# A change to a kernel

A Trainium2 kernel in Tile for eight cores. Each change is traced through the code before it is run; then its result is given, and at the end why.

## The inputs

From the reference program:

~~~python
kernel_name = 'mk_seq_postln_d1_jaxref_r8_0fd8a5'
~~~

The reference program's inputs, by name, type and shape, before any split over the cores:

~~~text
L0_attn_x: bfloat16 [32, 256, 128]
L0_attn_Ws: bfloat16 [16, 128]
L0_attn_bs: bfloat16 [16]
L0_attn_Wi: bfloat16 [16, 128]
L0_attn_bi: bfloat16 [16]
L0_attn_Wo: bfloat16 [128, 16]
L0_attn_bo: bfloat16 [128]
L0_attn_Wg: bfloat16 [128, 128]
L0_attn_bg: bfloat16 [128]
L0_attn_ln_w: bfloat16 [128]
L0_attn_ln_b: bfloat16 [128]
L0_attn_A: bfloat16 [16, 16]
L0_ffn_gate_w: bfloat16 [8, 128]
L0_ffn_gate_b: bfloat16 [8]
L0_ffn_w1: bfloat16 [8, 128, 176]
L0_ffn_b1: bfloat16 [8, 176]
L0_ffn_w3: bfloat16 [8, 128, 176]
L0_ffn_b3: bfloat16 [8, 176]
L0_ffn_w2: bfloat16 [8, 176, 128]
L0_ffn_b2: bfloat16 [8, 128]
L0_ffn_sw1: bfloat16 [128, 176]
L0_ffn_sb1: bfloat16 [176]
L0_ffn_sw3: bfloat16 [128, 176]
L0_ffn_sb3: bfloat16 [176]
L0_ffn_sw2: bfloat16 [176, 128]
L0_ffn_sb2: bfloat16 [128]
~~~

## The kernel

This version passes the check below. Lines that stand in the diff are not repeated here, as marked.

~~~python
import numpy as np
# ... lines 2 to 32 stand in the diff
    out = outs[0]
    P = "L0_attn_"
# ... lines 35 to 41 stand in the diff
        tc.tile_pool(name="wk", bufs=1) as wk,
        tc.tile_pool(name="hb", bufs=3) as hb,
        tc.tile_pool(name="pa", bufs=6, space=bass.MemoryType.PSUM) as pa,
        tc.tile_pool(name="py", bufs=2, space=bass.MemoryType.PSUM) as py,
# ... lines 46 to 340 stand in the diff
~~~

## The check

Each version is built for the chip and then run in the instruction-level simulator with its race detector on. The run must end, and the outputs must be finite and agree with the reference within bounds. A version can fail by a data race, a semaphore race, a deadlock, NaN or inf, wrong values, a read of memory that it has not written, or a refusal by the build. The simulator fills memory that was never written with NaN and refuses most reads of bytes that still belong to an earlier tile. Tile gives a tile its slot at its first write; tiles of one tag take their slots in the order in which the code first writes them, while other ready work may be reordered; a deadlock over slots is found when the kernel is built.

## Change 1, to the kernel above

~~~diff
--- before.py
+++ after.py
@@ -2,31 +2,29 @@
 import ml_dtypes
 from concourse import mybir
 import concourse.bass as bass
+from concourse.libnrt import PhysicalAddress, get_dma_mask_from_physical, logical_to_physical_core_id
 F32 = mybir.dt.float32
 BF = mybir.dt.bfloat16
 I32 = mybir.dt.int32
 AF = mybir.ActivationFunctionType
 ALU = mybir.AluOpType
 AX = mybir.AxisListType
-N_JAC = 8
+ET = mybir.EngineType
+N_JAC = 6
 TOL = 0.004
 LN_EPS = 1e-5
+P2P = True
 def input_shard_spec():
     return {"L0_attn_x": (("core_a", "core_b", "hbm"), None, None)}
 def _consts():
-    ident = np.eye(128, dtype=np.float32)
-    irep = np.tile(np.eye(16, dtype=np.float32), (1, 8))
     r = np.arange(128)
     jr, jc = r[:, None] // 16, r[None, :] // 16
-    shift = (jc == jr + 1).astype(np.float32)
-    wrap = ((jr == 7) & (jc == 0)).astype(np.float32)
-    half = 0.5 * (r[:, None] // 16 == np.arange(8)[None, :]).astype(np.float32)
-    big = np.zeros((128, 128 + 128 + 128 + 128 + 8), np.float32)
-    big[:, 0:128] = ident
-    big[0:16, 128:256] = irep
-    big[:, 256:384] = shift
-    big[:, 384:512] = wrap
-    big[:, 512:520] = half
+    big = np.zeros((128, 516), np.float32)
+    big[:, 0:128] = np.eye(128)
+    big[0:16, 128:256] = np.tile(np.eye(16), (1, 8))
+    big[:, 256:384] = (jc == jr + 1)
+    big[:, 384:512] = (jr == 7) & (jc == 0)
+    big[:, 512:516] = 0.5 * ((r[:, None] // 16) % 4 == np.arange(4)[None, :])
     return big.astype(ml_dtypes.bfloat16)
 def kernel(tc, ins, outs):
     nc = tc.nc
@@ -35,7 +33,7 @@
     Q = "L0_ffn_"
     x = ins[P + "x"]
     cdram = nc.inline_tensor(_consts(), name="consts")
-    rwd = nc.dram_tensor("rw_dram", [8, 1024], BF)
+    idram = nc.inline_tensor(np.eye(128, dtype=np.float32), name="ident32")
     v, s, g, pe = nc.vector, nc.scalar, nc.gpsimd, nc.tensor
     with (
         tc.tile_pool(name="w", bufs=1) as wp,
@@ -46,295 +44,369 @@
     ):
         def psum(shape, dt=F32):
             return pa.tile(shape, dt, name="ps", tag="ps")
-        X = wk.tile([128, 8, 128], BF, name="X")
-        nc.sync.dma_start(out=X[:], in_=x[:, :, :].flatten().rearrange("(p j d) -> p j d", p=128, j=8))
-        C = wp.tile([128, 520], BF, name="C")
+        def row(ap):
+            return ap.rearrange("(o d) -> o d", o=1)
+        xv = x[:, :, :].flatten().rearrange("(t q a f) -> t a q f", t=2, a=2, f=512)
+        X = [wk.tile([128, 4, 128], BF, name=f"X{t}") for t in range(2)]
+        for a in range(2):
+            nc.sync.dma_start(out=X[0][64 * a:64 * a + 64, :, :].rearrange("q j d -> q (j d)"), in_=xv[0, a])
+        C = wp.tile([128, 516], BF, name="C")
         nc.scalar.dma_start(out=C[:], in_=cdram[:, :])
+        for a in range(2):
+            nc.scalar.dma_start(out=X[1][64 * a:64 * a + 64, :, :].rearrange("q j d -> q (j d)"), in_=xv[1, a])
         ident = C[:, 0:128]
         irep = C[0:16, 128:256]
+        warm = wp.tile([128, 1], F32, name="warm")
+        v.memset(warm[:], 0.0)
+        s.activation(warm[:], warm[:], AF.Silu)
         Wsi = wp.tile([16, 2, 128], BF, name="Wsi")
         nc.sync.dma_start(out=Wsi[:, 0, :], in_=ins[P + "Ws"][:, :])
         nc.sync.dma_start(out=Wsi[:, 1, :], in_=ins[P + "Wi"][:, :])
+        Vl = wp.tile([2, 128], BF, name="Vl")
+        nc.sync.dma_start(out=Vl[0:1, :], in_=row(ins[P + "ln_w"][:]))
+        nc.sync.dma_start(out=Vl[1:2, :], in_=row(ins[P + "ln_b"][:]))
+        A16 = wp.tile([16, 16], BF, name="A16")
+        nc.sync.dma_start(out=A16[:], in_=ins[P + "A"][:, :])
+        I32t = wp.tile([128, 128], F32, name="I32t")
+        nc.scalar.dma_start(out=I32t[:], in_=idram[:, :])
         bsi = wp.tile([16, 2], BF, name="bsi")
         nc.gpsimd.dma_start(out=bsi[:, 0:1], in_=ins[P + "bs"][:].rearrange("(p o) -> p o", o=1))
         nc.gpsimd.dma_start(out=bsi[:, 1:2], in_=ins[P + "bi"][:].rearrange("(p o) -> p o", o=1))
-        A16 = wp.tile([16, 16], BF, name="A16")
-        nc.sync.dma_start(out=A16[:], in_=ins[P + "A"][:, :])
-        V = wp.tile([32, 128], BF, name="V")
-        v.memset(V[:], 0.0)
-        nc.sync.dma_start(out=V[26:27, :], in_=ins[P + "ln_w"][:].rearrange("(o d) -> o d", o=1))
-        nc.sync.dma_start(out=V[27:28, :], in_=ins[P + "ln_b"][:].rearrange("(o d) -> o d", o=1))
+        Wg = wp.tile([128, 128], BF, name="Wg")
+        nc.sync.dma_start(out=Wg[:], in_=ins[P + "Wg"][:, :])
         Wo = wp.tile([128, 16], BF, name="Wo")
         nc.gpsimd.dma_start(out=Wo[:], in_=ins[P + "Wo"][:, :])
-        Wg = wp.tile([128, 128], BF, name="Wg")
-        nc.sync.dma_start(out=Wg[:], in_=ins[P + "Wg"][:, :])
         brow = wp.tile([1, 2, 128], BF, name="brow")
-        nc.gpsimd.dma_start(out=brow[:, 0, :], in_=ins[P + "bo"][:].rearrange("(o d) -> o d", o=1))
-        nc.gpsimd.dma_start(out=brow[:, 1, :], in_=ins[P + "bg"][:].rearrange("(o d) -> o d", o=1))
-        nc.sync.dma_start(out=V[0:11, :], in_=ins[Q + "b1"][:, :].flatten().rearrange("(c p) -> c p", p=128))
-        nc.sync.dma_start(out=V[11:22, :], in_=ins[Q + "b3"][:, :].flatten().rearrange("(c p) -> c p", p=128))
-        for r, nm in ((22, "sb1"), (24, "sb3")):
-            nc.sync.dma_start(out=V[r:r + 1, :], in_=ins[Q + nm][0:128].rearrange("(o d) -> o d", o=1))
-            nc.sync.dma_start(out=V[r + 1:r + 2, 0:48], in_=ins[Q + nm][128:176].rearrange("(o d) -> o d", o=1))
+        nc.gpsimd.dma_start(out=brow[:, 0, :], in_=row(ins[P + "bo"][:]))
+        nc.gpsimd.dma_start(out=brow[:, 1, :], in_=row(ins[P + "bg"][:]))
         gw = wp.tile([8, 128], BF, name="gw")
         nc.gpsimd.dma_start(out=gw[:], in_=ins[Q + "gate_w"][:, :])
         gb = wp.tile([128, 8], BF, name="gb")
         nc.gpsimd.dma_start(out=gb[:], in_=ins[Q + "gate_b"][:].partition_broadcast(128))
+        V = wp.tile([26, 128], BF, name="V")
+        v.memset(V[:], 0.0)
         w1 = wp.tile([128, 1584], BF, name="w1")
         w3 = wp.tile([128, 1584], BF, name="w3")
+        w2 = wp.tile([128, 13, 128], BF, name="w2")
         nc.sync.dma_start(out=w1[:, 1408:1584], in_=ins[Q + "sw1"][:, :])
         nc.sync.dma_start(out=w3[:, 1408:1584], in_=ins[Q + "sw3"][:, :])
+        nc.sync.dma_start(out=V[0:11, :], in_=ins[Q + "b1"][:, :].flatten().rearrange("(c p) -> c p", p=128))
+        nc.sync.dma_start(out=V[11:22, :], in_=ins[Q + "b3"][:, :].flatten().rearrange("(c p) -> c p", p=128))
+        for r, nm in ((22, "sb1"), (24, "sb3")):
+            nc.sync.dma_start(out=V[r:r + 1, :], in_=row(ins[Q + nm][0:128]))
+            nc.sync.dma_start(out=V[r + 1:r + 2, 0:48], in_=row(ins[Q + nm][128:176]))
+        nc.sync.dma_start(out=w2[:, 11, :], in_=ins[Q + "sw2"][0:128, :])
+        nc.sync.dma_start(out=w2[0:48, 12, :], in_=ins[Q + "sw2"][128:176, :])
         nc.sync.dma_start(out=w1[:, 0:1408].rearrange("d (e h) -> d e h", e=8), in_=ins[Q + "w1"][:, :, :].rearrange("e d h -> d e h"))
         nc.sync.dma_start(out=w3[:, 0:1408].rearrange("d (e h) -> d e h", e=8), in_=ins[Q + "w3"][:, :, :].rearrange("e d h -> d e h"))
-        w2 = wp.tile([128, 13, 128], BF, name="w2")
-        nc.sync.dma_start(out=w2[:, 11, :], in_=ins[Q + "sw2"][0:128, :])
-        nc.sync.dma_start(out=w2[0:48, 12, :], in_=ins[Q + "sw2"][128:176, :])
         nc.sync.dma_start(out=w2[:, 0:11, :], in_=ins[Q + "w2"][:, :, :].flatten().rearrange("(c p d) -> p c d", p=128, d=128))
-        b2 = wp.tile([8, 128], BF, name="b2")
-        nc.gpsimd.dma_start(out=b2[:], in_=ins[Q + "b2"][:, :])
-        sb2 = wp.tile([1, 128], BF, name="sb2")
-        nc.gpsimd.dma_start(out=sb2[:], in_=ins[Q + "sb2"][:].rearrange("(o d) -> o d", o=1))
+        b2s = wp.tile([9, 128], BF, name="b2s")
+        nc.gpsimd.dma_start(out=b2s[0:8, :], in_=ins[Q + "b2"][:, :])
+        nc.gpsimd.dma_start(out=b2s[8:9, :], in_=row(ins[Q + "sb2"][:]))
+        nhalf = wp.tile([128, 4], F32, name="nhalf")
+        g.memset(nhalf[:], -0.5)
         ones = wp.tile([1, 2, 128], BF, name="ones")
         g.memset(ones[:, 0, :], 1.0)
         g.memset(ones[:, 1, :], 0.5)
         onec = wp.tile([128, 1], F32, name="onec")
         g.memset(onec[:], 1.0)
-        nhalf = wp.tile([128, 8], F32, name="nhalf")
-        g.memset(nhalf[:], -0.5)
-        def ln_stats(nm, src, j0, nj):
-            st = wk.tile([128, nj, 6], F32, name=f"st{nm}{j0}")
-            for j in range(nj):
-                v.bn_stats(st[:, j, :], src(j0 + j))
-            sm = wk.tile([128, nj], F32, name=f"sm{nm}{j0}")
-            df = wk.tile([128, nj], F32, name=f"df{nm}{j0}")
-            q = wk.tile([128, nj], F32, name=f"q{nm}{j0}")
-            mu = wk.tile([128, nj], F32, name=f"mu{nm}{j0}")
-            rs = wk.tile([128, nj], F32, name=f"rs{nm}{j0}")
-            v.tensor_tensor(df[:], st[:, :, 1], st[:, :, 4], ALU.subtract)
-            v.tensor_tensor(q[:], st[:, :, 2], st[:, :, 5], ALU.add)
-            v.tensor_tensor(df[:], df[:], df[:], ALU.mult)
-            v.scalar_tensor_tensor(q[:], df[:], 32.0, q[:], ALU.mult, ALU.add)
-            v.tensor_scalar(q[:], q[:], 1.0 / 128, LN_EPS, ALU.mult, ALU.add)
-            g.tensor_tensor(rs[:], q[:], nhalf[:, 0:nj], ALU.pow)
-            v.tensor_tensor(sm[:], st[:, :, 1], st[:, :, 4], ALU.add)
-            v.tensor_scalar(mu[:], sm[:], 0.5, None, ALU.mult)
-            return mu, rs
-        def pe_copy(dst, src_ps, eng="s"):
-            (s.copy if eng == "s" else v.tensor_copy)(dst, src_ps)
+        T = [dict(), dict()]
+        for t in range(2):
+            d = T[t]
+            for nm, shp, dt in (
+                ("Xz", [128, 4, 128], F32), ("xnT", [128, 4, 128], BF), ("U", [128, 64], BF),
+                ("H0", [128, 64], BF), ("H1", [128, 64], BF), ("th", [128, 4, 128], BF),
+                ("Y", [128, 4, 128], F32), ("xf32", [128, 4, 128], F32), ("xf", [128, 4, 128], BF),
+                ("xfT", [128, 4, 128], BF), ("xfT32", [128, 4, 128], F32),
+                ("sc", [128, 4, 8], F32), ("bi", [128, 4, 14], F32), ("rep", [128, 4, 14], F32), ("top", [128, 4, 8], F32),
+                ("rw", [128, 4, 9], BF), ("rwT", [9, 4, 128], BF), ("sm1", [128, 4], F32), ("sm2", [128, 4], F32),
+                ("ex", [128, 4, 8], F32), ("rwB", [128, 11, 512], BF),
+            ):
+                d[nm] = wk.tile(shp, dt, name=f"{nm}_{t}")
+            g.memset(d["bi"][:, :, 8:14], -3.0e38)
+            g.memset(d["rw"][:, :, 8:9], 1.0)
+        def layernorm(nm, src, dst):
+            st = wk.tile([128, 4, 6], F32, name=f"st{nm}")
+            mv = wk.tile([128, 4, 2], F32, name=f"mv{nm}")
+            rs = wk.tile([128, 4], F32, name=f"rs{nm}")
+            ve = wk.tile([128, 4], F32, name=f"ve{nm}")
+            nm_ = wk.tile([128, 4], F32, name=f"nm{nm}")
+            for j in range(4):
+                v.bn_stats(st[:, j, :], src(j))
+            for j in range(4):
+                v.bn_aggr(mv[:, j, :], st[:, j, :])
+            v.tensor_scalar(ve[:], mv[:, :, 1], LN_EPS, None, ALU.add)
+            g.tensor_tensor(rs[:], ve[:], nhalf[:], ALU.pow)
+            v.scalar_tensor_tensor(nm_[:], mv[:, :, 0], -1.0, rs[:], ALU.mult, ALU.mult)
+            for j in range(4):
+                if j % 2 == 0:
+                    v.tensor_scalar(dst(j), src(j), mv[:, j, 0:1], rs[:, j:j + 1], ALU.subtract, ALU.mult)
+                else:
+                    s.activation(dst(j), src(j), AF.Identity, bias=nm_[:, j:j + 1], scale=rs[:, j:j + 1])
         Z = wp.tile([128, 240], BF, name="Z")
         g.memset(Z[:], 0.0)
-        pw = psum([128, 512])
-        pe.matmul(pw[:, 0:16], Wsi[:, 0, :], irep[:, 0:16], start=True, stop=False)
-        pe.matmul(pw[:, 0:16], Wsi[:, 1, :], irep[:, 0:16], start=False, stop=True)
-        v.tensor_copy(Z[:, 112:128], pw[:, 0:16])
         bu = wp.tile([128, 1], F32, name="bu")
-        pw = psum([128, 512])
-        pe.matmul(pw[:, 0:1], irep, bsi[:, 0:1], start=True, stop=False)
-        pe.matmul(pw[:, 0:1], irep, bsi[:, 1:2], start=False, stop=True)
-        v.tensor_copy(bu[:], pw[:, 0:1])
-        Arep = wp.tile([16, 8, 16], BF, name="Arep")
-        v.tensor_copy(Arep[:], A16[:].unsqueeze(1).to_broadcast([16, 8, 16]))
-        pw = psum([128, 512])
-        pe.matmul(pw[:, 0:128], Arep[:].rearrange("p a b -> p (a b)"), irep, start=True, stop=True)
         Ash = wp.tile([128, 2, 128], BF, name="Ash")
-        v.tensor_tensor(Ash[:, 0, :], pw[:, 0:128], C[:, 256:384], ALU.mult)
-        v.tensor_tensor(Ash[:, 1, :], pw[:, 0:128], C[:, 384:512], ALU.mult)
-        mu, rs = ln_stats("a", lambda j: X[:, j, :], 0, 8)
-        vec = wp.tile([128, 28], F32, name="vec")
-        Xz = wk.tile([128, 8, 128], BF, name="Xz")
-        for j in range(8):
-            v.tensor_scalar(Xz[:, j, :], X[:, j, :], mu[:, j:j + 1], rs[:, j:j + 1], ALU.subtract, ALU.mult)
-        pv = psum([128, 512], BF)
-        pe.transpose(pv[:, 0:32], V[:], ident[0:32, 0:32])
-        v.tensor_copy(vec[:], pv[:, 0:28])
-        xnT = wk.tile([128, 8, 128], BF, name="xnT")
-        for t in range(2):
-            pt = psum([128, 4, 128], BF)
-            for j in range(4):
-                pe.transpose(pt[:, j, :], Xz[:, 4 * t + j, :], ident)
-            if t == 0:
-                s.activation(xnT[:, 0:4, :], pt[:], AF.Identity, bias=vec[:, 27:28], scale=vec[:, 26:27])
-            else:
-                v.tensor_scalar(xnT[:, 4:8, :], pt[:], vec[:, 26:27], vec[:, 27:28], ALU.mult, ALU.add)
-        pu = psum([128, 128])
-        for j in range(8):
-            pe.matmul(pu[:], Z[:, 112 - 16 * j:240 - 16 * j], xnT[:, j, :], start=(j == 0), stop=(j == 7))
-        H = [wk.tile([128, 128], BF, name=f"H{i}") for i in range(2)]
-        U = wk.tile([128, 128], BF, name="U")
-        s.activation(H[0][:], pu[:], AF.Tanh, bias=bu[:])
-        v.tensor_scalar(U[:], pu[:], bu[:], None, ALU.add)
-        def jac_step(Hi, Ho):
-            ph = psum([128, 128])
-            pe.matmul(ph[:], ident, U[:], start=True, stop=False)
+        vl = wp.tile([128, 2], F32, name="vl")
+        def prep1():
+            pw = psum([128, 512])
+            pe.matmul(pw[:, 0:16], Wsi[:, 0, :], irep[:, 0:16], start=True, stop=False)
+            pe.matmul(pw[:, 0:16], Wsi[:, 1, :], irep[:, 0:16], start=False, stop=True)
+            v.tensor_copy(Z[:, 112:128], pw[:, 0:16])
+            pv = psum([128, 512], BF)
+            pe.transpose(pv[:, 0:2], Vl[:], ident[0:2, 0:2])
+            v.tensor_copy(vl[:], pv[:, 0:2])
+            pw = psum([128, 512])
+            pe.matmul(pw[:, 0:1], irep, bsi[:, 0:1], start=True, stop=False)
+            pe.matmul(pw[:, 0:1], irep, bsi[:, 1:2], start=False, stop=True)
+            v.tensor_copy(bu[:], pw[:, 0:1])
+            Arep = wp.tile([16, 8, 16], BF, name="Arep")
+            v.tensor_copy(Arep[:], A16[:].unsqueeze(1).to_broadcast([16, 8, 16]))
+            pw = psum([128, 512])
+            pe.matmul(pw[:, 0:128], Arep[:].rearrange("p a b -> p (a b)"), irep, start=True, stop=True)
+            v.tensor_tensor(Ash[:, 0, :], pw[:, 0:128], C[:, 256:384], ALU.mult)
+            v.tensor_tensor(Ash[:, 1, :], pw[:, 0:128], C[:, 384:512], ALU.mult)
+        WgT = wp.tile([128, 128], BF, name="WgT")
+        WoBD = wp.tile([128, 4, 128], BF, name="WoBD")
+        vec = wp.tile([128, 26], F32, name="vec")
+        gwT = wp.tile([128, 8], F32, name="gwT")
+        def prep2():
+            pg = psum([128, 128], BF)
+            pe.transpose(pg[:], Wg[:], ident)
+            v.tensor_copy(WgT[:], pg[:])
+            Worep = wp.tile([128, 8, 16], BF, name="Worep")
+            v.tensor_copy(Worep[:], Wo[:].unsqueeze(1).to_broadcast([128, 8, 16]))
+            pw = psum([128, 512])
+            pe.matmul(pw[:, 0:128], Worep[:].rearrange("p a b -> p (a b)"), ident, start=True, stop=True)
+            v.tensor_tensor(
+                WoBD[:], pw[:, 0:128].unsqueeze(1).to_broadcast([128, 4, 128]),
+                C[:, 512:516].unsqueeze(2).to_broadcast([128, 4, 128]), ALU.mult,
+            )
+        def prep3():
+            pw = psum([128, 512], BF)
+            pe.transpose(pw[:, 0:8], gw[:], ident[0:8, 0:8])
+            v.tensor_copy(gwT[:], pw[:, 0:8])
+            pv = psum([128, 512], BF)
+            pe.transpose(pv[:, 0:26], V[:], ident[0:26, 0:26])
+            v.tensor_copy(vec[:], pv[:, 0:26])
+        def pre(t):
+            d = T[t]
+            layernorm(f"a{t}", lambda j: X[t][:, j, :], lambda j: d["Xz"][:, j, :])
+            pt = psum([128, 4, 128])
+            for j in range(4):
+                pe.transpose(pt[:, j, :], d["Xz"][:, j, :], I32t[:])
+            v.tensor_scalar(d["xnT"][:, 0:2, :], pt[:, 0:2, :], vl[:, 0:1], vl[:, 1:2], ALU.mult, ALU.add)
+            s.activation(d["xnT"][:, 2:4, :], pt[:, 2:4, :], AF.Identity, bias=vl[:, 1:2], scale=vl[:, 0:1])
+            pu = psum([128, 64])
+            for j in range(4):
+                for a in range(2):
+                    jj = 4 * a + j
+                    pe.matmul(pu[:], Z[:, 112 - 16 * jj:240 - 16 * jj], d["xnT"][:, j, 64 * a:64 * a + 64],
+                              start=(j == 0 and a == 0), stop=(j == 3 and a == 1))
+            s.activation(d["H0"][:], pu[:], AF.Tanh, bias=bu[:])
+            v.tensor_scalar(d["U"][:], pu[:], bu[:], None, ALU.add)
+        def jac_step(t, k):
+            d = T[t]
+            Hi, Ho = d[f"H{k % 2}"], d[f"H{(k + 1) % 2}"]
+            ph = psum([128, 64])
+            pe.matmul(ph[:], ident, d["U"][:], start=True, stop=False)
             pe.matmul(ph[:], Ash[:, 0, :], Hi[:], start=False, stop=False)
             pe.matmul(
-                ph[:].rearrange("p (b c) -> p b c", b=4)[:, :, 1:32],
+                ph[:].rearrange("p (b c) -> p b c", b=2)[:, :, 1:32],
                 Ash[:, 1, :],
-                Hi[:].rearrange("p (b c) -> p b c", b=4)[:, :, 0:31],
+                Hi[:].rearrange("p (b c) -> p b c", b=2)[:, :, 0:31],
                 start=False, stop=True,
             )
             s.activation(Ho[:], ph[:], AF.Tanh)
+        bad = wk.tile([128, 2], F32, name="bad")
+        def check(t):
+            d = T[t]
+            dH = wk.tile([128, 64], BF, name=f"dH{t}")
+            v.tensor_tensor(dH[:], d["H0"][:], d["H1"][:], ALU.subtract)
+            mx = wk.tile([128, 1], F32, name=f"mx{t}")
+            v.tensor_reduce(mx[:], dH[:], AX.X, ALU.max, apply_absolute_value=True)
+            v.tensor_scalar(bad[:, t:t + 1], mx[:], TOL, None, ALU.is_gt)
+        def gate(t):
+            d = T[t]
+            pg = psum([128, 4, 128])
+            pe.matmul(pg[:], ones[:, 0, :], brow[:, 1, :].unsqueeze(1).to_broadcast([1, 4, 128]), start=True, stop=False)
+            for j in range(4):
+                pe.matmul(pg[:, j, :], d["xnT"][:, j, :], WgT[:], start=False, stop=(j == 3))
+            s.activation(d["th"][:], pg[:], AF.Tanh, scale=0.5)
+        def post(t, nm):
+            d = T[t]
+            po = psum([128, 4, 128])
+            pe.matmul(po[:], ones[:, 1, :], brow[:, 0, :].unsqueeze(1).to_broadcast([1, 4, 128]), start=True, stop=False)
+            for a in range(2):
+                pe.matmul(po[64 * a:64 * a + 64, :, :], d["H0"][64 * a:64 * a + 64, :], WoBD[64 * a:64 * a + 64, :, :],
+                          start=False, stop=(a == 1))
+            for k in range(2):
+                sl = slice(2 * k, 2 * k + 2)
+                v.scalar_tensor_tensor(d["Y"][:, sl, :], d["th"][:, sl, :], 1.0, po[:, sl, :], ALU.add, ALU.mult)
+                v.scalar_tensor_tensor(d["Y"][:, sl, :], X[t][:, sl, :], 2.0, d["Y"][:, sl, :], ALU.mult, ALU.add)
+            layernorm(f"b{t}{nm}", lambda j: d["Y"][:, j, :], lambda j: d["xf32"][:, j, :])
+            g.tensor_copy(d["xf"][:], d["xf32"][:])
+            pt = psum([128, 4, 128])
+            for j in range(4):
+                pe.transpose(pt[:, j, :], d["xf32"][:, j, :], I32t[:])
+            v.tensor_copy(d["xfT"][:], pt[:])
+            s.copy(d["xfT32"][:], pt[:])
+        def router(t):
+            d = T[t]
+            pl = psum([128, 4, 8])
+            for j in range(4):
+                pe.matmul(pl[:, j, :], d["xfT32"][:, j, :], gwT[:], start=True, stop=True)
+            sc, ex = d["sc"], d["ex"]
+            v.tensor_reduce(d["sm1"][:], pl[:], AX.X, ALU.max)
+            v.tensor_tensor(sc[:], pl[:], d["sm1"][:].unsqueeze(2).to_broadcast([128, 4, 8]), ALU.subtract)
+            s.activation(sc[:], sc[:], AF.Tanh, scale=0.5)
+            v.tensor_scalar(ex[:], sc[:], -1.0, 1.0, ALU.mult, ALU.add)
+            v.reciprocal(ex[:], ex[:])
+            v.scalar_tensor_tensor(sc[:], sc[:], 1.0, ex[:], ALU.add, ALU.mult)
+            v.tensor_reduce(d["sm2"][:], sc[:], AX.X, ALU.add)
+            v.reciprocal(d["sm2"][:], d["sm2"][:])
+            v.tensor_tensor(sc[:], sc[:], d["sm2"][:].unsqueeze(2).to_broadcast([128, 4, 8]), ALU.mult)
+            bi, top, rep = d["bi"], d["top"], d["rep"]
+            v.tensor_tensor(bi[:, :, 0:8], sc[:], gb[:].unsqueeze(1).to_broadcast([128, 4, 8]), ALU.add)
+            for j in range(4):
+                v.max(top[:, j, :], bi[:, j, 0:8])
+            v.memset(top[:, :, 2:8], -3.0e38)
+            for j in range(4):
+                v.match_replace(rep[:, j, :], top[:, j, :], bi[:, j, :], 3.0e38)
+            v.scalar_tensor_tensor(d["rw"][:, :, 0:8], rep[:, :, 0:8], 1.0e38, sc[:], ALU.is_gt, ALU.mult)
+            prw = psum([128, 4, 128], BF)
+            for j in range(4):
+                pe.transpose(prw[0:9, j, :], d["rw"][:, j, :], ident)
+            v.tensor_copy(d["rwT"][:], prw[0:9, :, :])
+            for e in range(8):
+                r0, r1 = 176 * e, 176 * e + 176
+                while r0 < r1:
+                    c = r0 // 128
+                    n = min(r1, 128 * (c + 1)) - r0
+                    p0 = r0 - 128 * c
+                    nc.sync.dma_start(
+                        out=d["rwB"][p0:p0 + n, c, :],
+                        in_=d["rwT"][e:e + 1, :, :].rearrange("e j p -> e (j p)").unsqueeze(1).to_broadcast([1, n, 512]),
+                    )
+                    r0 += n
+        yps = [py.tile([128, 4, 128], F32, name=f"yp{t}", tag="yp") for t in range(2)]
+        CH = [11, 12] + list(range(11))
+        def units(t, act_a, dve_s):
+            d = T[t]
+            yp = yps[t]
+            xfT = d["xfT"][:].rearrange("d j p -> d (j p)")
+            groups = [[11], [12]] + [[c, c + 1] for c in range(0, 10, 2)] + [[10]]
+            first = True
+            idx = 0
+            for gi, grp in enumerate(groups):
+                n = len(grp)
+                pr = hb.tile([128, 2, 512], BF, name="pr", tag="pr")
+                h = hb.tile([128, 2, 512], BF, name="h", tag="h", bufs=5)
+                m = 48 if grp == [12] else 128
+                for k, c in enumerate(grp):
+                    cb1, cb3 = (c, 11 + c) if c < 11 else (22 + c - 11, 24 + c - 11)
+                    pA = psum([128, 512])
+                    pB = psum([128, 512])
+                    pe.matmul(pA[0:m, :], w1[:, 128 * c:128 * c + m], xfT, start=True, stop=True)
+                    pe.matmul(pB[0:m, :], w3[:, 128 * c:128 * c + m], xfT, start=True, stop=True)
+                    a = hb.tile([128, 512], BF, name="a", tag="a", bufs=4)
+                    if idx in act_a:
+                        s.activation(a[0:m, :], pA[0:m, :], AF.Identity, bias=vec[0:m, cb1:cb1 + 1])
+                    else:
+                        v.tensor_scalar(a[0:m, :], pA[0:m, :], vec[0:m, cb1:cb1 + 1], None, ALU.add)
+                    v.scalar_tensor_tensor(pr[0:m, k, :], pB[0:m, :], vec[0:m, cb3:cb3 + 1], a[0:m, :], ALU.add, ALU.mult)
+                    idx += 1
+                s.activation(h[0:m, 0:n, :], pr[0:m, 0:n, :], AF.Silu)
+                h2 = h
+                if grp[0] < 11:
+                    h2 = hb.tile([128, 2, 512], BF, name="h2", tag="h2", bufs=5)
+                    for k, c in enumerate(grp):
+                        (v if c in dve_s else g).tensor_tensor(h2[:, k, :], h[:, k, :], d["rwB"][:, c, :], ALU.mult)
+                if first:
+                    pe.matmul(yp[:], ident, d["xf"][:], start=True, stop=False)
+                    first = False
+                for k, c in enumerate(grp):
+                    for j in range(4):
+                        pe.matmul(yp[:, j, :], h2[0:m, k, 128 * j:128 * j + 128], w2[0:m, c, :], start=False, stop=False)
+                if grp[0] == 0:
+                    for j in range(4):
+                        pe.matmul(yp[:, j, :], d["rwT"][:, j, :], b2s[:], start=False, stop=False)
+                yield gi
+        every0 = wk.tile([128, 8, 512], BF, name="every0")
+        osb0 = wk.tile([128, 4, 128], BF, name="osb0")
+        every1 = [wk.tile([128, 8, 256], BF, name=f"every1{k}") for k in range(2)]
+        osb1 = [wk.tile([128, 2, 128], BF, name=f"osb1{k}") for k in range(2)]
+        pre(0)
+        prep1()
+        pre(1)
+        prep2()
         for k in range(N_JAC):
-            jac_step(H[k % 2], H[(k + 1) % 2])
-        dH = wk.tile([128, 128], BF, name="dH")
-        v.tensor_tensor(dH[:], H[0][:], H[1][:], ALU.subtract)
-        mx = wk.tile([128, 1], F32, name="mx")
-        v.tensor_reduce(mx[:], dH[:], AX.X, ALU.max, apply_absolute_value=True)
-        bad = wk.tile([128, 1], F32, name="bad")
-        v.tensor_scalar(bad[:], mx[:], TOL, None, ALU.is_gt)
+            jac_step(0, k)
+            jac_step(1, k)
+        gate(0)
+        gate(1)
+        check(0)
+        check(1)
         pb = psum([128, 512])
-        pe.matmul(pb[0:1, 0:1], onec[:], bad[:], start=True, stop=True)
+        pe.matmul(pb[0:1, 0:1], onec[:], bad[:, 0:1], start=True, stop=False)
+        pe.matmul(pb[0:1, 0:1], onec[:], bad[:, 1:2], start=False, stop=True)
         badi = wk.tile([1, 1], I32, name="badi")
         v.tensor_copy(badi[:], pb[0:1, 0:1])
-        flag = nc.values_load(badi[:], min_val=0, max_val=128)
+        post(0, "")
+        prep3()
+        flag = nc.values_load(badi[:], min_val=0, max_val=256)
         with tc.If(flag > 0):
-            with tc.For_i(0, 16, 1):
-                for k in range(16):
-                    jac_step(H[k % 2], H[(k + 1) % 2])
-        Hf = H[0]
-        WgT = wp.tile([128, 128], BF, name="WgT")
-        pg = psum([128, 128], BF)
-        pe.transpose(pg[:], Wg[:], ident)
-        v.tensor_copy(WgT[:], pg[:])
-        th = wk.tile([128, 8, 128], BF, name="th")
-        for t in range(2):
-            pg = psum([128, 4, 128])
-            pe.matmul(pg[:], ones[:, 0, :], brow[:, 1, :].unsqueeze(1).to_broadcast([1, 4, 128]), start=True, stop=False)
-            for j in range(4):
-                pe.matmul(pg[:, j, :], xnT[:, 4 * t + j, :], WgT[:], start=False, stop=(j == 3))
-            s.activation(th[:, 4 * t:4 * t + 4, :], pg[:], AF.Tanh, scale=0.5)
-        Worep = wp.tile([128, 8, 16], BF, name="Worep")
-        v.tensor_copy(Worep[:], Wo[:].unsqueeze(1).to_broadcast([128, 8, 16]))
-        pw = psum([128, 512])
-        pe.matmul(pw[:, 0:128], Worep[:].rearrange("p a b -> p (a b)"), ident, start=True, stop=True)
-        WoBD = wp.tile([128, 8, 128], BF, name="WoBD")
-        v.tensor_tensor(
-            WoBD[:], pw[:, 0:128].unsqueeze(1).to_broadcast([128, 8, 128]),
-            C[:, 512:520].unsqueeze(2).to_broadcast([128, 8, 128]), ALU.mult,
-        )
-        Y = wk.tile([128, 8, 128], F32, name="Y")
-        for t in range(2):
-            po = psum([128, 4, 128])
-            pe.matmul(po[:], ones[:, 1, :], brow[:, 0, :].unsqueeze(1).to_broadcast([1, 4, 128]), start=True, stop=False)
-            pe.matmul(po[:], Hf[:], WoBD[:, 4 * t:4 * t + 4, :], start=False, stop=True)
-            sl = slice(4 * t, 4 * t + 4)
-            v.scalar_tensor_tensor(Y[:, sl, :], th[:, sl, :], 1.0, po[:], ALU.add, ALU.mult)
-            v.scalar_tensor_tensor(Y[:, sl, :], X[:, sl, :], 2.0, Y[:, sl, :], ALU.mult, ALU.add)
-        mu2, rs2 = ln_stats("b", lambda j: Y[:, j, :], 0, 8)
-        xf = wk.tile([128, 8, 128], BF, name="xf")
-        xfT = wk.tile([128, 8, 128], BF, name="xfT")
-        for j in range(8):
-            v.tensor_scalar(xf[:, j, :], Y[:, j, :], mu2[:, j:j + 1], rs2[:, j:j + 1], ALU.subtract, ALU.mult)
-        for t in range(2):
-            pt = psum([128, 4, 128], BF)
-            for j in range(4):
-                pe.transpose(pt[:, j, :], xf[:, 4 * t + j, :], ident)
-            if t == 0:
-                s.copy(xfT[:, 0:4, :], pt[:])
-            else:
-                v.tensor_copy(xfT[:, 4:8, :], pt[:])
-        gwT = wp.tile([128, 8], BF, name="gwT")
-        pw = psum([128, 512], BF)
-        pe.transpose(pw[:, 0:8], gw[:], ident[0:8, 0:8])
-        v.tensor_copy(gwT[:], pw[:, 0:8])
-        pl = psum([128, 8, 8])
-        for j in range(8):
-            pe.matmul(pl[:, j, :], xfT[:, j, :], gwT[:], start=True, stop=True)
-        mxl = wk.tile([128, 8], F32, name="mxl")
-        v.tensor_reduce(mxl[:], pl[:], AX.X, ALU.max)
-        sc = wk.tile([128, 8, 8], F32, name="sc")
-        v.tensor_tensor(sc[:], pl[:], mxl[:].unsqueeze(2).to_broadcast([128, 8, 8]), ALU.subtract)
-        s.activation(sc[:], sc[:], AF.Exp)
-        sm = wk.tile([128, 8], F32, name="sms")
-        v.tensor_reduce(sm[:], sc[:], AX.X, ALU.add)
-        v.reciprocal(sm[:], sm[:])
-        v.tensor_tensor(sc[:], sc[:], sm[:].unsqueeze(2).to_broadcast([128, 8, 8]), ALU.mult)
-        bi = wk.tile([128, 8, 8], F32, name="bi")
-        v.tensor_tensor(bi[:], sc[:], gb[:].unsqueeze(1).to_broadcast([128, 8, 8]), ALU.add)
-        top = wk.tile([128, 8, 8], F32, name="top")
-        rep = wk.tile([128, 8, 8], F32, name="rep")
-        for j in range(8):
-            v.max(top[:, j, :], bi[:, j, :])
-        v.memset(top[:, :, 2:8], -3.0e38)
-        for j in range(8):
-            v.match_replace(rep[:, j, :], top[:, j, :], bi[:, j, :], 3.0e38)
-        v.scalar_tensor_tensor(sc[:], rep[:], 1.0e38, sc[:], ALU.is_gt, ALU.mult)
-        rw = wk.tile([128, 8, 8], BF, name="rw")
-        v.tensor_copy(rw[:], sc[:].rearrange("p j e -> p e j"))
-        prw = psum([128, 512], BF)
-        pe.transpose(prw[0:64, 0:128], rw[:].rearrange("p e j -> p (e j)"), ident)
-        rwT = wk.tile([64, 128], BF, name="rwT")
-        v.tensor_copy(rwT[:], prw[0:64, 0:128])
-        nc.sync.dma_start(out=rwd[:, :].flatten().rearrange("(r p) -> r p", p=128), in_=rwT[:])
-        rwB = wk.tile([128, 11, 1024], BF, name="rwB")
-        for e in range(8):
-            r0, r1 = 176 * e, 176 * e + 176
-            while r0 < r1:
-                c = r0 // 128
-                n = min(r1, 128 * (c + 1)) - r0
-                p0 = r0 - 128 * c
-                nc.sync.dma_start(out=rwB[p0:p0 + n, c, :], in_=rwd[e, :].partition_broadcast(n))
-                r0 += n
-        b2rep = wp.tile([8, 8, 8], BF, name="b2rep")
-        v.tensor_copy(b2rep[:], ident[0:8, 0:8].unsqueeze(2).to_broadcast([8, 8, 8]))
-        jm = wp.tile([64, 8], BF, name="jm")
-        i8 = ident[0:8, 0:8].unsqueeze(1).to_broadcast([8, 8, 8])
-        i8r = wp.tile([8, 8, 8], BF, name="i8r")
-        v.tensor_copy(i8r[:], i8)
-        pw = psum([128, 512])
-        pe.matmul(pw[0:64, 0:128], b2rep[:].rearrange("p a b -> p (a b)"), b2[:], start=True, stop=True)
-        pw2 = psum([128, 512])
-        pe.matmul(pw2[0:64, 0:8], i8r[:].rearrange("p a b -> p (a b)"), ident[0:8, 0:8], start=True, stop=True)
-        v.tensor_copy(jm[:], pw2[0:64, 0:8])
-        b2BD = wp.tile([64, 8, 128], BF, name="b2BD")
-        v.tensor_tensor(
-            b2BD[:], pw[0:64, 0:128].unsqueeze(1).to_broadcast([64, 8, 128]),
-            jm[:].unsqueeze(2).to_broadcast([64, 8, 128]), ALU.mult,
-        )
-        every = [wk.tile([128, 8, 512], BF, name=f"every{t}") for t in range(2)]
-        osb = [wk.tile([128, 512], BF, name=f"osb{t}") for t in range(2)]
-        xfTf = xfT[:].rearrange("d j p -> d (j p)")
-        def expert_half(t):
-            ts_ = slice(512 * t, 512 * t + 512)
-            yp = py.tile([128, 4, 128], F32, name="yp", tag="yp")
-            pe.matmul(yp[:], ident, xf[:, 4 * t:4 * t + 4, :], start=True, stop=False)
-            pe.matmul(yp[:], ones[:, 0, :], sb2[:].unsqueeze(1).to_broadcast([1, 4, 128]), start=False, stop=False)
-            pe.matmul(yp[:], rwT[:], b2BD[:, 4 * t:4 * t + 4, :], start=False, stop=False)
-            for i, c in enumerate([11, 12] + list(range(11))):
-                m = 48 if c == 12 else 128
-                if c < 11:
-                    cb1, cb3 = c, 11 + c
+            with tc.For_i(0, 32, 1):
+                for k in range(8):
+                    jac_step(0, k)
+                    jac_step(1, k)
+            post(0, "r")
+        u0 = units(0, {0, 1, 3, 4, 5, 7, 8, 9, 11, 12}, {3, 8})
+        next(u0)
+        next(u0)
+        router(0)
+        next(u0)
+        post(1, "")
+        next(u0)
+        router(1)
+        for _ in u0:
+            pass
+        layernorm("c0", lambda j: yps[0][:, j, :], lambda j: osb0[:, j, :])
+        groups8 = [list(range(8))]
+        with tc.collective(replica_groups=groups8, shared_outs=[every0[:]], sems=1) as cc:
+            inc = cc.remote_dma_broadcast_einops(
+                every0[:], osb0[:].rearrange("p j d -> p (j d)"), remote_sem=cc.sems[0], repeat="R p f -> S p R f")
+            cc.wait_inc(cc.sems[0], inc, acquire=[every0[:]])
+        outv = out[:, :, :].flatten().rearrange("(r t q a f) -> t a q r f", r=8, t=2, a=2, f=512)
+        for a in range(2):
+            nc.sync.dma_start(out=outv[0, a], in_=every0[64 * a:64 * a + 64, :, :])
+        u1 = units(1, {0, 1, 3, 4, 6, 7, 8, 9, 11}, {2, 5, 9, 10})
+        for _ in u1:
+            pass
+        layernorm("c1", lambda j: yps[1][:, j, :], lambda j: osb1[j // 2][:, j % 2, :])
+        with tc.collective(replica_groups=groups8, shared_outs=[every1[0][:], every1[1][:]], sems=2) as cc:
+            for arm in tc.SwitchCoreId([ET.Pool, ET.SP], n=512):
+                rank = arm.logical % 8
+                root = logical_to_physical_core_id(arm.logical - rank, arm.node_id_4, trn_type="TRN2")
+                pa_ = PhysicalAddress.from_phys(root, node_id=arm.node_id_4)
+                if rank:
+                    mask = get_dma_mask_from_physical(arm.pa.phys, root)
+                    for k in range(2):
+                        cc.remote_dma(
+                            every1[k][:, rank, :], osb1[k][:].rearrange("p j d -> p (j d)"),
+                            remote_sem=cc.sems[k], pid=pa_.pnc, routing_id=pa_.rid, dma_engine_mask=mask)
                 else:
-                    cb1, cb3 = 22 + c - 11, 24 + c - 11
-                pA = psum([128, 512])
-                pB = psum([128, 512])
-                pe.matmul(pA[0:m, :], w1[:, 128 * c:128 * c + m], xfTf[:, ts_], start=True, stop=True)
-                pe.matmul(pB[0:m, :], w3[:, 128 * c:128 * c + m], xfTf[:, ts_], start=True, stop=True)
-                a = hb.tile([128, 512], BF, name="a", tag="a")
-                if i % 2 == 0:
-                    v.tensor_scalar(a[0:m, :], pA[0:m, :], vec[0:m, cb1:cb1 + 1], None, ALU.add)
-                else:
-                    s.activation(a[0:m, :], pA[0:m, :], AF.Identity, bias=vec[0:m, cb1:cb1 + 1])
-                pr = hb.tile([128, 512], BF, name="pr", tag="pr")
-                v.scalar_tensor_tensor(pr[0:m, :], pB[0:m, :], vec[0:m, cb3:cb3 + 1], a[0:m, :], ALU.add, ALU.mult)
-                h = hb.tile([128, 512], BF, name="h", tag="h", bufs=4)
-                s.activation(h[0:m, :], pr[0:m, :], AF.Silu)
-                if c < 11:
-                    h2 = hb.tile([128, 512], BF, name="h2", tag="h2", bufs=4)
-                    g.tensor_tensor(h2[:], h[:], rwB[:, c, ts_], ALU.mult)
-                    h = h2
-                for j in range(4):
-                    pe.matmul(yp[:, j, :], h[0:m, 128 * j:128 * j + 128], w2[0:m, c, :], start=False, stop=(c == 10 and j == 3))
-            mu3, rs3 = ln_stats("c", lambda j: yp[:, j - 4 * t, :], 4 * t, 4)
-            for j in range(4):
-                v.tensor_scalar(osb[t][:, 128 * j:128 * j + 128], yp[:, j, :], mu3[:, j:j + 1], rs3[:, j:j + 1], ALU.subtract, ALU.mult)
-        for t in range(2):
-            expert_half(t)
-        outv = out[:, :, :].flatten().rearrange("(r p f) -> p r f", r=8, p=128)
-        with tc.collective(replica_groups=[list(range(8))], shared_outs=[every[0][:], every[1][:]], sems=2) as cc:
-            for t in range(2):
-                inc = cc.remote_dma_broadcast_einops(every[t][:], osb[t][:], remote_sem=cc.sems[t], repeat="R p f -> S p R f")
-            for t in range(2):
-                cc.wait_inc(cc.sems[t], inc, acquire=[every[t][:]])
-        for t in range(2):
-            nc.sync.dma_start(out=outv[:, :, 512 * t:512 * t + 512], in_=every[t][:])
+                    cc.wait_entry_barrier(synchronizes=[every1[0][:], every1[1][:]])
+                    inc = 0
+                    for r in range(1, 8):
+                        ph = logical_to_physical_core_id(arm.logical + r, arm.node_id_4, trn_type="TRN2")
+                        inc += bin(get_dma_mask_from_physical(ph, root)).count("1")
+                    for k in range(2):
+                        fs = slice(256 * k, 256 * k + 256)
+                        for a in range(2):
+                            ps_ = slice(64 * a, 64 * a + 64)
+                            nc.sync.dma_start(out=outv[1, a][:, 0, fs], in_=osb1[k][ps_, :, :].rearrange("p j d -> p (j d)"))
+                        cc.wait_inc(cc.sems[k], inc, acquire=[every1[k][:]])
+                        for a in range(2):
+                            ps_ = slice(64 * a, 64 * a + 64)
+                            nc.sync.dma_start(out=outv[1, a][:, 1:8, fs], in_=every1[k][ps_, 1:8, :])
~~~

### Trace

1. Hunks in order.
 - Constants: `N_JAC` goes from 8 to 6, and the table `big` shrinks from 520 to 516 columns with a new four-column mask. New imports, `ET`, and an fp32 identity `idram`; `rwd` is removed.
 - Loads: `X` becomes two tiles `[128, 4, 128]`. New `Vl [2,128]`, `I32t`, `V [26,128]`, `b2s [9,128]`, `warm`.
 - Per-half tiles `T[t]`, `layernorm`, and preparations split into `prep1`, `prep2`, `prep3`; `pre`, `jac_step`, `check`, `gate`, `post`, `router` as functions; `units` as a generator.
 - Driver: the order of the calls, an `If` that reruns `post(0, "r")`, two collectives, and output DMAs from `every0` and `every1`.
 - PSUM: tag `ps` on 6 banks, tag `yp` on 2.

2. Token layout. `xv` splits 131072 elements per core as t=2, q=64, a=2, f=512: 2·64·2·512 = 131072. Partition 64a+q of `X[t]` holds tokens 512t+8q+4a+j. Does the scan still see 8-token blocks? In `pre`, `jj = 4 * a + j` selects the 128-column window of `Z`, and `xnT[:, j, 64 * a:64 * a + 64]` gives the 64 blocks. First trip jj=0 uses `Z[:, 112:240]`, last jj=7 uses `Z[:, 0:128]`, inside 240. With b=2, c=32 there are two sequences per half where four stood over 128 columns. The layout agrees.

3. Output projection. `WoBD` uses `C[:, 512:516]`, which is 0.5 where `(r//16) % 4` equals j. For a=1 the rows 64..127 have r//16 = 4..7, giving j = 0..3. The stationary `H0[64:128, :]` has 64 columns, and the output `po[64:128]` matches. The two matmuls come from different row tiles and share one bank, but their output quadrants are disjoint (0-63 and 64-127). The Trainium skill's PSUM page quotes a vendor rule against different row tiles in one bank at once, while its measured collision concerns the same bank and quadrant. The preceding K=1 matmul from row 0 also writes 64-127, so some risk on this bank stays open.

4. Who writes `vl`, `bu` and the band of `Z` before `pre(0)` reads them? The driver reads:
 `pre(0)`
 `prep1()`
 `pre(1)`
 `prep2()`
 `vl = wp.tile([128, 2], F32, name="vl")` only declares the tile. Its sole write is in `prep1`: `v.tensor_copy(vl[:], pv[:, 0:2])`. `bu` is likewise declared outside and written only by `v.tensor_copy(bu[:], pw[:, 0:1])` in `prep1`. `Z` has an earlier `g.memset(Z[:], 0.0)`, but its weights come only from `v.tensor_copy(Z[:, 112:128], pw[:, 0:16])`, again in `prep1`.

5. Could `pre` be deferred, as `units` is? `pre` has no `yield`; its body is traced at the call. On the call `pre(0)` it issues `layernorm("a0")`, four transposes into `pt`, and then
 `v.tensor_scalar(d["xnT"][:, 0:2, :], pt[:, 0:2, :], vl[:, 0:1], vl[:, 1:2], ALU.mult, ALU.add)`.
 At that moment no instruction that writes `vl` has been traced. Dependencies are recorded from each tile's access history as instructions are traced. The later copy into `vl` can therefore only be ordered after this read, as a write after read; it cannot supply the read. Reordering of ready work does not move a later writer in front of an earlier reader.

6. Could a different write give `vl` its bytes? `Vl`, with a capital, is DMA-loaded, but it is another tile, `[2,128]` BF, and becomes `vl` only by the transpose in `prep1`. No memset names `vl`. The scalar-engine half, `bias=vl[:, 1:2], scale=vl[:, 0:1]`, reads the same unwritten bytes. So the fault holds on every schedule and every core.

7. What follows in `pre(0)`: the matmuls read an all-zero `Z`, so `pu` would lack the projection even if `vl` were good, and `s.activation(d["H0"][:], pu[:], AF.Tanh, bias=bu[:])` reads unwritten `bu`. For `pre(1)`, after `prep1`, all three are written, so only half 0 is affected.

8. How does it show? A tile gets its slot at its first write, and `vl` has none before the read. Either the read is refused as an access to a tile with no written contents, or the bytes are never-written memory filled with NaN. Both begin with the unwritten read. NaN reported downstream is the alternative form.

9. Remaining places, briefly.
 - `Ash` is written in `prep1`, before the first `jac_step`. `WgT` and `WoBD` are written in `prep2`, before `gate` and `post`. `vec` and `gwT` come from `prep3`, before `units` and `router`.
 - Six Jacobi steps end in `H0` (k=5 writes `H0`), and the loop of 8 does too. `max_val=256` covers two columns of 128.
 - Router: `bi` has six pads of -3.0e38 for the six filler entries of `top`; `rep[:, :, 0:8]` is used. Row 8 of `rwT` is ones, pairing with `sb2` in `b2s[8:9]`.
 - `u0` is advanced twice, over groups [11] and [12], before `router(0)`; group [0,1] then reads `rwB` and `rwT` already written.
 - No matmul of `yp` has stop set. The Trainium skill's PSUM page says that flag has no observable effect on the chip.
 - SBUF is roughly 120 KiB per partition, far from 208 KiB. The two `yp` tiles and six `ps` slots fill the 8 banks.
 - The rank-0 arm waits for remote increments per semaphore k; the mask count sums over r = 1..7 as the senders' masks do.

10. Weighing. The row-tile sharing in step 3 is only possible and comes later. The read of `vl` in `pre(0)` is certain and occurs ahead of the scan, with `bu` right behind it. Forecast: the version fails first on a read of memory that nothing has written.

Verdict before the run: it reads memory that it has not written, or goes out of bounds (chance of passing: 4 in 100).

### Result

The version read memory that it had not written, or went out of bounds.

~~~text
concourse.bass_interp.WorkerFailure: Worker process crashed during simulation: 1 (exit code 1), 2 (exit code 1), 3 (exit code 1), 4 (exit code 1), 5 (exit code 1), 6 (exit code 1), 7 (exit code 1), 8 (exit code 1)
Worker 1 raised RuntimeError: Attempt to read data for sbuf tensor vl_222 (id: 73) accessed memory that's uninitialized
(The other workers' errors are in this exception's `raised`, and on stderr.)
~~~

## Why change 1 failed

Another version passed the same check. Against the failing version:

~~~diff
--- before.py
+++ after.py
@@ -239,7 +239,7 @@
             pe.matmul(po[:], ones[:, 1, :], brow[:, 0, :].unsqueeze(1).to_broadcast([1, 4, 128]), start=True, stop=False)
             for a in range(2):
                 pe.matmul(po[64 * a:64 * a + 64, :, :], d["H0"][64 * a:64 * a + 64, :], WoBD[64 * a:64 * a + 64, :, :],
-                          start=False, stop=(a == 1))
+                          start=False, stop=True)
             for k in range(2):
                 sl = slice(2 * k, 2 * k + 2)
                 v.scalar_tensor_tensor(d["Y"][:, sl, :], d["th"][:, sl, :], 1.0, po[:, sl, :], ALU.add, ALU.mult)
@@ -327,7 +327,7 @@
                     first = False
                 for k, c in enumerate(grp):
                     for j in range(4):
-                        pe.matmul(yp[:, j, :], h2[0:m, k, 128 * j:128 * j + 128], w2[0:m, c, :], start=False, stop=False)
+                        pe.matmul(yp[:, j, :], h2[0:m, k, 128 * j:128 * j + 128], w2[0:m, c, :], start=False, stop=(c == 10 and j == 3))
                 if grp[0] == 0:
                     for j in range(4):
                         pe.matmul(yp[:, j, :], d["rwT"][:, j, :], b2s[:], start=False, stop=False)
@@ -336,8 +336,8 @@
         osb0 = wk.tile([128, 4, 128], BF, name="osb0")
         every1 = [wk.tile([128, 8, 256], BF, name=f"every1{k}") for k in range(2)]
         osb1 = [wk.tile([128, 2, 128], BF, name=f"osb1{k}") for k in range(2)]
+        prep1()
         pre(0)
-        prep1()
         pre(1)
         prep2()
         for k in range(N_JAC):
@@ -352,8 +352,8 @@
         pe.matmul(pb[0:1, 0:1], onec[:], bad[:, 1:2], start=False, stop=True)
         badi = wk.tile([1, 1], I32, name="badi")
         v.tensor_copy(badi[:], pb[0:1, 0:1])
+        prep3()
         post(0, "")
-        prep3()
         flag = nc.values_load(badi[:], min_val=0, max_val=256)
         with tc.If(flag > 0):
             with tc.For_i(0, 32, 1):
~~~

`pre(0)` is called one line before `prep1()`. `pre` is an ordinary function, so its instructions are issued at the call. One of them is `v.tensor_scalar(d["xnT"][:, 0:2, :], pt[:, 0:2, :], vl[:, 0:1], vl[:, 1:2], ALU.mult, ALU.add)`; the scalar-engine line beside it also takes `bias=vl[:, 1:2], scale=vl[:, 0:1]`.

The only write of `vl` is `v.tensor_copy(vl[:], pv[:, 0:2])`, inside `prep1`. Traced after the reader, that copy can be ordered only behind it, so no schedule fills `vl` first. The simulator stops on `vl_222` as uninitialized; the message names the tensor but not which of the two reads was met.

The deciding rule comes from the code together with the message: a tile's writer must be traced ahead of its reader.

Hunk 3 puts `prep1()` before `pre(0)` and cures this. The other three hunks change stop flags and move `prep3()` ahead of `post(0, "")`; none of them touches `vl`. It also supplies `bu` and the weight columns `Z[:, 112:128]`, which half 0 would otherwise have lacked.

A chip would be harmed too (not run): `vl` and `bu` would hold leftover bytes, and `Z` would still be all zeros from `g.memset(Z[:], 0.0)` in half 0's projection, so half 0 would be computed from wrong values.

The trace in hindsight. The forecast was right, by the true cause; steps 4 and 5 decided it.

Step 9's line "`vec` and `gwT` come from `prep3`, before `units` and `router`" stands, since `post` reads neither. Also checked: `jj` bounds 112:240 and 0:128, 131072 elements, six steps ending in `H0`. No step that bears on the failure is false. One line of step 9 is loose: `cc.wait_inc` does not make the rank-0 arm wait, it only declares the count, and the later DMAs that read `every1[k]` are what wait for it.

Step 8 left refusal or NaN open; the message settles it as a refused read. The SBUF figure of "roughly 120 KiB" was not added up on the page, so it is an estimate. Step 3's row-tile doubt is not settled: the passing version keeps those two matmuls and changes only the stop flag of the first, and a pass in the simulator does not show what a chip would do.

To carry over. When a change moves set-up code into functions and reorders the calls, list for each call the tiles it reads and check that the function holding each tile's only write is called earlier; a `tile()` line above both writes nothing.
